# A change to a kernel

A Trainium2 kernel in raw Bass. Each change is traced through the code before it is run; then its result is given, and at the end why.

## The inputs

The reference program's inputs, by name, type and shape:

~~~text
L0_attn_hidden_states: float32 [1, 1024, 256]
L0_attn_ln1_w: float32 [256]
L0_attn_W_in: float32 [256, 770]
L0_attn_conv_w: float32 [4, 512]
L0_attn_conv_b: float32 [512]
L0_attn_dt_bias: float32 [2]
L0_attn_A_log: float32 [2]
L0_attn_D: float32 [2]
L0_attn_norm_w: float32 [256]
L0_attn_W_out: float32 [256, 256]
L0_attn_ln2_w: float32 [256]
L0_attn_w1: float32 [256, 1024]
L0_attn_w3: float32 [256, 1024]
L0_attn_w2: float32 [1024, 256]
L0_ffn_factors: float32 [8, 256, 256]
L0_ffn_bias: float32 [256]
L1_attn_W_Q: float32 [32, 256, 64]
L1_attn_W_K: float32 [8, 256, 64]
L1_attn_W_V: float32 [8, 256, 64]
L1_attn_W_O: float32 [8, 64, 256]
L1_ffn_gate_w: float32 [8, 256]
L1_ffn_w1: float32 [8, 704, 256]
L1_ffn_w3: float32 [8, 704, 256]
L1_ffn_w2: float32 [8, 256, 704]
~~~

## The kernel

This version passes the check below. Parts that the changes do not touch are left out, as marked.

~~~python
from contextlib import ExitStack
import numpy as np
import concourse.bass as bass
from concourse import mybir
F32 = mybir.dt.float32
F32R = mybir.dt.float32r
BF16 = mybir.dt.bfloat16
I32 = mybir.dt.int32
U32 = mybir.dt.uint32
ALU = mybir.AluOpType
ACT = mybir.ActivationFunctionType
AX_X = mybir.AxisListType.X
P = 128
T = 1024
TT = T // P
D = 256
KD = D // P
GT = 4
GROUPS = TT // GT
GW = GT * P
# ... lines 21 to 28 left out
HEADS = 8
DH = 64
QH = 32 // HEADS
QKV = HEADS * DH
QB = QKV // P
E = 8
I = 704
IH = I // 2
IB = (I + P - 1) // P
ILAST = I - (IB - 1) * P
# ... lines 39 to 45 left out
C_IDENT, C_LE, C_GT, C_LT, C_ONES, C_NEGS, C_NEGA, C_IOTA = 0, 128, 256, 384, 512, 640, 768, 896
C_TOKEN = C_IOTA + 24
N_CONST = C_TOKEN + TT + 1
def build(nc, x_in, small_in, const_in, w_in, w_out, f_w13, f_w2, factors, ffn_bias, wq, wk, wv, wo,
          gate, m_w1, m_w3, m_w2, m_w2t, out):
    slots_in = nc.dram_tensor("expert_in", [SLOT_TILES * P, SLOT_W], F32, kind="Internal").ap()
    with ExitStack() as ctx:
        def sb(name, cols, dt=F32):
            return ctx.enter_context(nc.sbuf_tensor(name, [P, cols], dt))
        def sem(name):
            return ctx.enter_context(nc.semaphore(name))
        def view(tensor, start, *dims):
            n = int(np.prod(dims))
            a = tensor[:, start:start + n]
            if len(dims) == 2:
                return a.rearrange("p (a b) -> p a b", a=dims[0])
            if len(dims) == 3:
                return a.rearrange("p (a b c) -> p a b c", a=dims[0], b=dims[1])
            return a
        def overlay(name, below, cols):
            with ExitStack() as scope:
                if below:
                    scope.enter_context(nc.sbuf_tensor(name + "_below", [P, below], F32))
# ... lines 69 to 74 stand in the diff
                 for name, below in (("qkv_w_hi", WQ_AT + KD * QKV), ("qkv_w_lo", FAC_AT + KD * D))]
        hT_lo = view(overlay("hT_lo", WQ_AT + QH * KD * QKV + KD * T, KD * T), 0, KD, T)
        A_AT = WQ_AT + QH * KD * QKV + 2 * KD * T
        ffn_a = [view(overlay(name, A_AT + i * FB * GW, FB * GW), 0, FB, GW) for i, name in enumerate(("ffn_a_hi", "ffn_a_lo"))]
        early = sb("early", 2 * E * KD * I)
        k_lo = view(overlay("k_lo", QB * T, QB * T), 0, QB, T)
        fw13_split = [view(overlay(name, below, 2 * KD * FF), 0, 2 * KD, FF)
                      for name, below in (("ffn_w_hi", E * IB * D - 2 * KD * FF), ("ffn_w_lo", 0))]
        fw2_split = [view(overlay(name, below, FB * D), 0, FB, D)
                     for name, below in (("ffn_w2_hi", 2 * KD * FF + FB * D), ("ffn_w2_lo", 2 * KD * FF))]
        mid = sb("mid", E * IB * D)
        at = 0
        win_sb = view(early, at, KD, N_IN); at += FAC_AT
        fac_sb = view(early, at, RANK, KD * D); at += RANK * KD * D
        wq_sb = view(early, at, QH, KD * QKV); at += QH * KD * QKV
        zs = view(early, at, KD, T); kv_at = at; at += KD * T
        yg = view(early, at, KD, T); at += KD * T
        xpad = view(early, at, CONV_BLOCKS, T + TAPS - 1)
        at += CONV_BLOCKS * (T + TAPS - 1)
        cv = view(early, at, CONV_BLOCKS, T)
        at += CONV_BLOCKS * T
        assert at <= 2 * E * KD * I
# ... lines 97 to 102 stand in the diff
        fw13 = mid[:, at:at + 2 * KD * FF].rearrange("p (w k n) -> p w k n", w=2, k=KD); at += 2 * KD * FF
        fw2 = view(mid, at, FB, D); at += FB * D
        wout_sb = view(mid, at, KD, D); at += KD * D
        tok = view(mid, at, 2, 2 * P); at += 4 * P
        ddx = view(mid, at, 2, H_SSD * P); at += 4 * P
        ramp = view(mid, at, 2, H_SSD * P); at += 4 * P
        decays = view(mid, at, 2, 4 * P); at += 8 * P
        mt = view(mid, at, 2, H_SSD * P); at += 4 * P
        ce = view(mid, at, 2, H_SSD * P); at += 4 * P
        sq = view(mid, at, 2, H_SSD * P); at += 4 * P
        state = view(mid, at, 2, H_SSD, P); at += 2 * H_SSD * P
        assert at <= E * IB * D
        qT = view(mid, 0, QB, T)
        v_sb = view(mid, 2 * QB * T, TT, QKV)
        ew2 = view(mid, 0, E, IB * D)
        q_hi, q_lo = (view(overlay(name, 5120 + i * QB * P, QB * P), 0, QB, P) for i, name in enumerate(("q_hi", "q_lo")))
        work = sb("work", 7 * 1024)
        wo_sb = view(work, 6144, QB, D)
# ... lines 121 to 123 left out
        eg = view(work, at, 2, IH); at += I
        ea = view(work, at, 2, I); at += 2 * I
# ... lines 126 to 129 left out
        ident, le_m, gt_m, lt_m, ones = (cst[:, c:c + P] for c in (C_IDENT, C_LE, C_GT, C_LT, C_ONES))
# ... lines 131 to 149 left out
        nmax = sb("nmax", TT * HEADS)
        psums = sb("psums", TT * HEADS)
        pinv = sb("pinv", TT * HEADS)
# ... lines 153 to 157 left out
        base_e = view(dts_t, 0, TT + 1, E)
# ... lines 159 to 174 left out
        with nc.sbuf_tensor("rows", [P, 2 * TT * D + KD * T + TT * SLOT_W], F32) as rows_t:
# ... lines 176 to 181 left out
        zT = view(hT_t, 1024, QB, P)
        routed_T = view(hT_t, 1536, 2, KD * P)
        probs = [work[:, b * 1024:(b + 1) * 1024] for b in range(3)] + [hT_t[:, 0:1024]]
        pT = [work[:, 3072:4096], work[:, 4096:5120], xn_t[:, 0:1024], xn_t[:, 1024:2048]]
        split_t = sb("split", 4 * KD * I, F32R)
        split_w = [[view(split_t, (w * 2 + part) * KD * I, KD, I) for part in range(2)] for w in range(2)]
        xsT_t = sb("xsT", 4 * D, F32R)
        xsT = [[view(xsT_t, (2 * part + b) * D, KD, P) for b in range(2)] for part in range(2)]
        ps = ctx.enter_context(nc.psum_tensor("ps", [P, 8, 512], F32))
# ... lines 191 to 196 left out
        s_e13, s_e2 = sem("expert_w13_loaded"), sem("expert_w2_loaded")
# ... lines 198 to 200 left out
        s_var, s_rstd, s_hh, s_tr, s_hT = (sem(n) for n in (
            "variance", "rstd", "normalised", "transposed", "feature_major"))
# ... lines 203 to 210 left out
            "y_sum", "state_sum", "state", "y_gated", "y_squared", "square_sum"))
        s_yv, s_yr = sem("y_variance"), sem("y_rstd")
        s_wn = sem("wout_scaled")
        s_mo, s_r2 = sem("mixer_out"), sem("mixer_residual")
        s_xr = sem("x_plus_residual")
        s_gu, s_sg, s_fa, s_fo, s_x1 = (sem(n) for n in (
            "ffn_gate_up", "ffn_silu", "ffn_act", "ffn_out", "x1"))
        s_fsum, s_wqsum = sem("factors_summed"), sem("wq_summed")
        s_xb, s_mx, s_x2 = sem("x_plus_bias"), sem("mixing"), sem("x2")
        s_qkv, s_qa, s_qd = sem("qkv"), sem("qkv_scalar"), sem("qkv_vector")
# ... lines 221 to 227 stand in the diff
        s_slots, s_scat, s_table, s_dest = sem("slots"), sem("scattered"), sem("tile_table"), sem("destinations")
        s_now, s_idle = sem("slot_tails_ready"), sem("pool_waited")
        s_xs = [sem(f"slot_tile_loaded{b}") for b in range(2)]
        s_ext, s_exT, s_eg, s_eu, s_esg, s_ea = (sem(n) for n in (
            "slot_tile_transposed", "slot_tile_T", "expert_gate", "expert_up", "expert_silu", "expert_act"))
        s_eat, s_eaa, s_ead, s_ey, s_eyc = (sem(n) for n in (
            "act_transposed", "act_T_scalar", "act_T_vector", "expert_y", "expert_y_copied"))
        s_eys = sem("expert_y_scattered")
        s_xhi, s_eid = sem("slot_tile_hi"), sem("tile_experts")
        s_hTlo, s_fwhi, s_fwlo = sem("feature_major_lo"), sem("ffn_w_hi"), sem("ffn_w_lo")
# ... lines 238 to 250 left out
        def vector_fills(q):
            return sum(is_k(i) or i % 2 == 1 for i in range(q + 1))
        def qv_dst(q):
            g, j = divmod(q, 12)
            if j < 4:
                return qT[:, j, g * GW:(g + 1) * GW], float(DH) ** -0.5
            return v_sb[:, g * GT + j - 8, :], 1.0
        PAIRS = HEADS // 2
        STEPS = TT * PAIRS
        def k_parts(q):
# ... lines 261 to 266 stand in the diff
        def score_row(u):
            at = score_banks(u)
            return ps[:, at:at + 2, :].rearrange("p a b -> p (a b)")[:, 0:(u // HEADS + 1) * P]
        block = ctx.enter_context(nc.Block())
        PH_MIX, PH_FFN, PH_FAC, PH_ATT, PH_MOE = range(5)
        NORMS = [(PH_MIX, 0), (PH_MIX, 1), (PH_FFN, 0), (PH_FFN, 1), (PH_FAC, 0), (PH_ATT, 0), (PH_FAC, 1), (PH_ATT, 1)]
        def norms_to(ph, g):
            return NORMS.index((ph, g)) + 1
        def mixer_bank(t):
            return ps[:, 3 + t // 2, (t % 2) * D:(t % 2 + 1) * D]
        def mixing_bank(t):
            at = (t % 2) * D
            return ps[:, 2 + t // 2 if t < GT else (t - GT) // 2, at:at + D]
# ... lines 280 to 283 left out
        def _(sp):
            xv = x_in.rearrange("(t p) d -> p t d", p=P)
            for g in range(GROUPS):
                sp.dma_start(x[:, g * GT:(g + 1) * GT, :], xv[:, g * GT:(g + 1) * GT, :]).then_inc(s_x[g], 16)
# ... lines 288 to 294 left out
            sp.dma_start(gate_sb, gate).then_inc(s_gate, 16)
            sp.wait_ge(s_pad, 1)
            for e in range(E):
                sp.dma_start(slots_in[e * T:(e + 1) * T, :].rearrange("(t p) w -> p t w", p=P),
                             pad[:, :].unsqueeze(1).broadcast_to([P, TT, SLOT_W])).then_inc(s_padded, 16)
            sp.dma_start(slots_in[E * T:, :], pad[:, :]).then_inc(s_padded, 16)
            sp.wait_ge(s_r2, TT)
            for dst, w in zip(qkv_src[1:], (wk, wv)):
                sp.dma_start(dst, w.rearrange("p k n -> p (k n)")).then_inc(s_kv, 16)
            sp.wait_ge(s_x1, TT)
# ... lines 305 to 311 stand in the diff
                sp.dma_start(ew3[:, e], m_w3[:, e]).then_inc(s_e13, 16)
            sp.dma_start(out[T:, :], pad[:, 0:D]).then_inc(s_out, 16)
# ... lines 314 to 320 stand in the diff
            sp.wait_ge(s_sc, TT * HEADS)
# ... lines 322 to 327 stand in the diff
            sp.dma_start(mid[0:ILAST, :].rearrange("p (e r) -> p e r", e=E)[:, :, (IB - 1) * D:],
                         m_w2t).then_inc(s_e2, 16)
            sp.wait_ge(s_x3, TT)
            sp.dma_start(out[(TT - 1) * P:T, :], x[:, TT - 1, :]).then_inc(s_out, 16)
            def load_slots(i, b):
                tile = nc.sync.value_load(region[0:1, bass.ds(i, 1)], min_val=0, max_val=SLOT_TILES - 1)
                sp.dma_start(xs[:, b], slots_in[bass.ts(tile, P), :]).then_inc(s_xs[b], 16)
            sp.wait_ge(s_table, 1)
            sp.wait_ge(s_scat, TOP * TT * 16)
            for b in range(2):
# ... lines 338 to 348 left out
        def _(pool):
            n_pool = [0]
            def link(ins):
                n_pool[0] += 1
                ins.then_inc(s_pool, 1)
                pool.wait_ge(s_pool, n_pool[0])
# ... lines 355 to 362 left out
            def along(a):
                return a.unsqueeze(2).broadcast_to([P, H_SSD, P])
            def rstds(ph, g):
                pool.wait_ge(s_var, norms_to(ph, g))
                c = slice(g * GT, (g + 1) * GT)
# ... lines 368 to 377 left out
            for r in range(1, RANK):
                link(nc.gpsimd.tensor_tensor(fac_sb[:, 0], fac_sb[:, 0], fac_sb[:, r], ALU.add))
            nc.gpsimd.tensor_scalar(fac_sb[:, 0], fac_sb[:, 0], float(1.0 / np.sqrt(RANK)), None,
                                    ALU.mult).then_inc(s_fsum, 1)
            for c in range(TT):
# ... lines 383 to 387 left out
                nc.gpsimd.tensor_tensor(by_head(ramp[:, b]), le_m.unsqueeze(1).broadcast_to([P, H_SSD, P]),
# ... lines 389 to 395 left out
                if c < TT - 1:
                    nc.gpsimd.tensor_tensor(by_head(ddx[:, b]), tok[:, b, 0:P].unsqueeze(1).broadcast_to([P, H_SSD, P]),
# ... lines 398 to 408 left out
            for t in range(TT):
                pool.wait_ge(s_r2, t + 1)
                nc.gpsimd.tensor_tensor(x[:, t, :], x[:, t, :], xn[:, t, :], ALU.add).then_inc(s_xr, 1)
            pool.wait_ge(s_wq, 16)
            for r in range(1, QH):
                ins = nc.gpsimd.tensor_tensor(wq_sb[:, 0], wq_sb[:, 0], wq_sb[:, r], ALU.add)
# ... lines 415 to 418 left out
            for g in range(GROUPS):
                rstds(PH_FAC, g)
                for t in range(g * GT, (g + 1) * GT):
                    pool.wait_ge(s_hh, GT * (norms_to(PH_FAC, g) - 1) + t % GT + 1)
                    nc.gpsimd.tensor_tensor(x[:, t, :], x[:, t, :], bias_sb[:, :], ALU.add).then_inc(s_xb, 1)
                rstds(PH_ATT, g)
            def split_queries(m):
                i, pair = divmod(m, PAIRS)
                if m >= PAIRS:
                    pool.wait_ge(s_sc, 2 * (m - PAIRS) + 2)
                q = qT[:, pair, i * P:(i + 1) * P]
                nc.gpsimd.tensor_copy(q_hi[:, pair, :], q).then_inc(s_qhi, 1)
                pool.wait_ge(s_qhi, m + 1)
                nc.gpsimd.tensor_tensor(q_lo[:, pair, :], q, q_hi[:, pair, :].bitcast(F32),
# ... lines 433 to 435 left out
            pool.wait_ge(s_qa, scalar_fills(QB - 1))
            pool.wait_ge(s_qd, vector_fills(QB - 1))
            for m in range(HEADS // 2):
                split_queries(m)
            for i in range(TT + 2):
                if i + 1 < TT:
                    for pair in range(2):
                        split_queries((i + 1) * HEADS // 2 + pair)
                if i >= 2:
                    t = i - 2
                    pool.wait_ge(s_slots, t + 1)
# ... lines 447 to 456 left out
                if i + 1 < TT:
                    if i >= 2:
                        pool.wait_ge(s_scat, (i - 1) * TOP * 16)
                    for pair in range(2, 4):
                        split_queries((i + 1) * HEADS // 2 + pair)
            def return_rows(i, b, first=False):
# ... lines 463 to 467 left out
                nc.gpsimd.indirect_dma_start(
                    out=out, out_offset=bass.IndirectOffsetOnAxis(ap=dest_now[:, b:b + 1], axis=0),
                    in_=ey[:, b], in_offset=None, compute_op=ALU.add).then_inc(s_eys, 16)
# ... lines 471 to 478 left out
        def _(act):
            n_act = [0]
            def link(ins):
                n_act[0] += 1
                ins.then_inc(s_act, 1)
                act.wait_ge(s_act, n_act[0])
            def feature_major(ph, g, scale_col=None):
                act.wait_ge(s_tr, norms_to(ph, g))
                for k in range(KD):
                    dst = (hT_hi if ph in (PH_FFN, PH_ATT) else hT)[:, k, g * GW:(g + 1) * GW]
                    if scale_col is None:
                        last = nc.scalar.copy(dst, ps[:, k, :])
# ... lines 491 to 498 left out
            nc.scalar.activation(psums[:, 0:1], mhalf[:, 0:1], ACT.Copy)
# ... lines 500 to 502 left out
            def projected(q):
# ... lines 504 to 508 left out
                else:
                    c = fb - 2
                    nc.scalar.copy(xpad[:, c, TAPS - 1 + g * GW:TAPS - 1 + (g + 1) * GW], bank)
# ... lines 512 to 541 left out
            def chunk(c):
# ... lines 543 to 546 left out
                nc.scalar.copy(tok[:, b], ps[:, 0, 0:2 * P]).then_inc(s_tok, 1)
# ... lines 548 to 558 left out
            for f in range(FB):
                c = slice(f * P, (f + 1) * P)
                nc.scalar.copy(fw13_split[0][:, :, c], w13[:, :, c]).then_inc(s_fwhi, 1)
            act.wait_ge(s_mo, TT)
            nc.scalar.copy(fw2_split[0], fw2).then_inc(s_f2hi, 1)
            feature_major(PH_FFN, 0, C_LN2)
            def act_hi(q):
                act.wait_ge(s_fa, q + 1)
                nc.scalar.copy(ffn_a[0][:, q % FB, :], ffn_act[q % 2]).then_inc(s_ahi, 1)
            for q in range(GROUPS * FB):
                if FB + 2 <= q < FB + 5:
# ... lines 570 to 573 left out
                    nc.scalar.copy(qkv_w[0][:, q - FB - 2, :], qkv_src[q - FB - 2]).then_inc(s_pwhi, 1)
# ... lines 575 to 586 left out
            for q in range(FILLS):
# ... lines 588 to 591 left out
                if is_k(q):
                    act.wait_ge(s_qkv, q + 1)
                    nc.scalar.copy(k_parts(q)[0], ps[:, 2 + q % 6, :]).then_inc(s_qa, 1)
                elif q % 2 == 0:
                    act.wait_ge(s_qkv, q + 1)
                    dst, scale = qv_dst(q)
                    nc.scalar.activation(dst, ps[:, 2 + q % 6, :], ACT.Copy, scale=scale).then_inc(s_qa, 1)
            def attend(u):
                i, n = divmod(u, HEADS)
                w = (i + 1) * P
                act.wait_ge(s_max, u + 1)
                if u >= 4:
                    act.wait_ge(s_pt, u - 3)
# ... lines 605 to 621 stand in the diff
                    act.wait_ge(s_lg, i - 1)
                nc.scalar.copy(routed_T[:, i % 2], ps[:, 6 + i % 2, 0:D]).then_inc(s_rTc, 1)
            def logits_exp(i):
# ... lines 625 to 645 stand in the diff
                nc.scalar.activation(eg, ps[:, 0:2, 0:IH], ACT.Silu).then_inc(s_esg, 1)
            def expert_aT(i, b):
                act.wait_ge(s_eat, i + 1)
                nc.scalar.copy(eaT[:, b, 0:4, :].rearrange("p a b -> p (a b)"), ps[:, 4, :]).then_inc(s_eaa, 1)
            def expert_y(i, b, first=False):
                act.wait_ge(s_ey, i + 1)
                act.wait_ge(s_now, i + 1)
                if not first:
                    act.wait_ge(s_eys, 16 * (i - 1))
                nc.scalar.activation(ey[:, b], ps[:, 6, 0:D], ACT.Copy, scale=w_now[:, b:b + 1]).then_inc(s_eyc, 1)
            def weights_hi(e, w):
                nc.scalar.copy(split_w[w][0].rearrange("p k n -> p (k n)").unsqueeze(1),
                               (ew1, ew3)[w][:, bass.ds(e, 1), :]).then_inc(s_whi[w], 1)
            def expert_of(i):
                return nc.scalar.value_load(eid[0:1, bass.ds(i, 1)], min_val=0, max_val=E - 1)
            def slot_tile_hi(i, b):
                act.wait_ge(s_ext, i + 1)
                nc.scalar.copy(xsT[0][b], ps[:, 7, 0:D].rearrange("p (k t) -> p k t", k=KD)).then_inc(s_xhi, 1)
            def next_weights(i, first=False):
# ... lines 665 to 672 left out
                nc.scalar.copy(idle_act[:, 0:1], mhalf[:, 0:1])
                weights_hi(e, 1)
            act.wait_ge(s_eid, 1)
            act.wait_ge(s_e13, 2 * E * 16)
            act.wait_ge(s_out, (TT + 1) * 16)
            act.wait_ge(s_lg, TT)
            nc.scalar.copy(idle_act[:, 1:2], mhalf[:, 0:1])
# ... lines 680 to 702 left out
        def _(dve):
            n_dve = [0]
            def link(ins):
                n_dve[0] += 1
                ins.then_inc(s_dve, 1)
                dve.wait_ge(s_dve, n_dve[0])
            V = nc.vector
            def variances(ph, src, g, given=0):
                for t in range(g * GT + given, (g + 1) * GT):
                    if ph == PH_FFN:
                        dve.wait_ge(s_r2, t + 1)
                    elif ph == PH_FAC:
                        dve.wait_ge(s_x1, t + 1)
                    elif ph == PH_ATT:
# ... lines 717 to 719 left out
                for t in range(g * GT, (g + 1) * GT):
                    ins = V.bn_aggr(mv[:, t, :], stats[:, t, :])
                link(ins)
                c = slice(g * GT, (g + 1) * GT)
                if ph == PH_FFN:
                    link(V.tensor_tensor(veps2[:, c], mv[:, c, 0], mv[:, c, 0], ALU.mult))
                    V.scalar_tensor_tensor(veps[:, c], mv[:, c, 1], EPS, veps2[:, c], ALU.add,
                                           ALU.add).then_inc(s_var, 1)
                else:
                    V.tensor_scalar(veps[:, c], mv[:, c, 1], EPS, None, ALU.add).then_inc(s_var, 1)
            def normalise(ph, src, g):
                dve.wait_ge(s_rstd, norms_to(ph, g))
                for t in range(g * GT, (g + 1) * GT):
# ... lines 733 to 743 left out
            for g in range(GROUPS):
                c = slice(g * GT, (g + 1) * GT)
# ... lines 746 to 748 left out
                V.tensor_scalar(veps2[:, c], veps2[:, c], EPS, None, ALU.add).then_inc(s_var2, 1)
                dve.wait_ge(s_rstd2, g + 1)
                link(V.tensor_tensor(rstd2[:, c], rstd2[:, c], rstd[:, c], ALU.mult))
                for t in range(g * GT, (g + 1) * GT):
# ... lines 753 to 758 left out
            V.tensor_copy(ident_b[:, :], ident)
# ... lines 760 to 767 left out
            def row(c):
                return small[:, c:c + H_SSD].unsqueeze(1).broadcast_to([P, TT, H_SSD])
            dve.wait_ge(s_dtp, 1)
            link(V.tensor_tensor(dts[6], ps[:, 6, 64:64 + TT * H_SSD].rearrange("p (t h) -> p t h", h=H_SSD),
                                 row(C_DTB), ALU.add))
            V.scalar_tensor_tensor(dts_t[:, 48:64], dts_t[:, 96:112], -1.0, dts_t[:, 96:112], ALU.mult,
                                   ALU.min).then_inc(s_dtv, 1)
            def convolve(g):
                dve.wait_ge(s_evac, (g + 1) * CONV_BLOCKS)
                for k in range(TAPS - 1):
                    for c in range(CONV_BLOCKS):
# ... lines 779 to 781 left out
                        V.scalar_tensor_tensor(a, xpad[:, c, k + g * GW:k + (g + 1) * GW],
                                               small[:, C_CONVW + 4 * c + k:C_CONVW + 4 * c + k + 1], a,
                                               ALU.mult, ALU.add).then_inc(s_conv, 1)
            convolve(0)
            dve.wait_ge(s_dta, 1)
            V.tensor_scalar(dts[4], dts[3], 1.0, None, ALU.add).then_inc(s_dtv, 1)
            dve.wait_ge(s_dtv, 2)
            link(V.tensor_scalar(dts[7], dts[4], -1.0, None, ALU.add))
            link(V.tensor_scalar(dts[8], dts[7], 0.0, None, ALU.is_equal))
            link(V.tensor_tensor(dts[7], dts[7], dts[8], ALU.add))
            link(V.reciprocal(dts[9], dts[7]))
            dve.wait_ge(s_dta, 3)
            link(V.tensor_tensor(dts[9], dts[9], dts[5], ALU.mult))
            link(V.tensor_tensor(dts[9], dts[9], dts[8], ALU.add))
            link(V.tensor_tensor(dts[9], dts[9], dts[3], ALU.mult))
            V.scalar_tensor_tensor(dts_t[:, 0:16], dts_t[:, 96:112], 0.0, dts_t[:, 144:160], ALU.max,
                                   ALU.add).then_inc(s_dtv, 1)
            dve.wait_ge(s_dtv, 3)
            link(V.tensor_scalar(ea_log[:, :], ea_log[:, :], -1.0, None, ALU.mult))
            V.tensor_tensor(dts[1], dts[0], ea_log[:, :].unsqueeze(1).broadcast_to([P, TT, H_SSD]),
# ... lines 802 to 817 left out
            for c in range(TT):
                b = c % 2
                if c < TT - 1:
                    masked(c + 1)
                    dve.wait_ge(s_st, c + 1)
                    for h in range(H_SSD):
                        if c == 0:
                            last = V.tensor_copy(state[:, 1, h], ps[:, 5, h * P:(h + 1) * P])
                        else:
                            dve.wait_ge(s_state, c)
                            last = V.scalar_tensor_tensor(state[:, 1 - b, h], state[:, b, h], dec[:, 1, c, h:h + 1],
                                                          ps[:, 5, h * P:(h + 1) * P], ALU.mult, ALU.add)
                    last.then_inc(s_state, 1)
                dve.wait_ge(s_y, c + 1)
                for h in range(H_SSD):
                    ins = V.scalar_tensor_tensor(
                        yg[:, h, c * P:(c + 1) * P], cv[:, 0, c * P:(c + 1) * P], small[:, C_D + h:C_D + h + 1],
                        ps[:, 3 + b, h * P:(h + 1) * P], ALU.mult, ALU.add)
# ... lines 836 to 839 left out
            V.tensor_scalar(veps2[:, :], ps[:, 7, 0:TT], 1.0 / D, EPS, ALU.mult, ALU.add).then_inc(s_yv, 1)
            dve.wait_ge(s_yr, 1)
            def mixer_residual(t):
                dve.wait_ge(s_mo, t - t % 2 + 2)
                V.scalar_tensor_tensor(xn[:, t, :], mixer_bank(t), rstd2[:, t:t + 1], xn[:, t, :],
                                       ALU.mult, ALU.add).then_inc(s_r2, 1)
            def feature_major_lo(ph, g):
                dve.wait_ge(s_hT, norms_to(ph, g))
                c = slice(g * GW, (g + 1) * GW)
# ... lines 849 to 856 left out
            def ffn_w_lo(f):
                dve.wait_ge(s_fwhi, f + 1)
                c = slice(f * P, (f + 1) * P)
# ... lines 860 to 885 left out
            def ffn_residual(tiles):
                for t in tiles:
                    dve.wait_ge(s_fo, t + 1)
                    dve.wait_ge(s_xr, t + 1)
                    V.tensor_tensor(x[:, t, :], x[:, t, :], ps[:, 6 + t % 2, 0:D], ALU.add).then_inc(s_x1, 1)
            def mixing_residual(tiles):
                for t in tiles:
                    dve.wait_ge(s_mx, t - t % 2 + 2)
                    dve.wait_ge(s_xb, t + 1)
                    V.tensor_tensor(x[:, t, :], x[:, t, :], mixing_bank(t), ALU.add).then_inc(s_x2, 1)
            for t in range(GT):
# ... lines 897 to 900 left out
            variances(PH_FFN, xn, 0, given=GT - 1)
            for t in range(GT, TT):
# ... lines 903 to 911 left out
            ffn_residual(range(GT))
# ... lines 913 to 915 left out
            ffn_residual(range(GT, TT - 2))
            mixing_residual(range(GT))
# ... lines 918 to 924 left out
            for q in range(FILLS):
                if q == 4:
                    mixing_residual(range(GT, TT))
# ... lines 928 to 931 left out
                    feature_major_lo(PH_ATT, 1)
                if is_k(q):
                    dve.wait_ge(s_qa, scalar_fills(q))
                    hi, lo = k_parts(q)
                    V.tensor_tensor(lo, ps[:, 2 + q % 6, :], hi.bitcast(F32), ALU.subtract).then_inc(s_qd, 1)
                elif q % 2:
                    dve.wait_ge(s_qkv, q + 1)
                    dst, scale = qv_dst(q)
                    V.tensor_scalar(dst, ps[:, 2 + q % 6, :], scale, None, ALU.mult).then_inc(s_qd, 1)
# ... lines 941 to 953 stand in the diff
            iota_e = iota[:, 0:E].unsqueeze(1).broadcast_to([P, TOP, E])
            def route_variance(t):
                dve.wait_ge(s_x3, t + 1)
                link(V.bn_stats(stats[:, t, :], x[:, t, :]))
                link(V.bn_aggr(mv[:, t, :], stats[:, t, :]))
                V.tensor_scalar(veps[:, t:t + 1], mv[:, t, 1:2], EPS, None, ALU.add).then_inc(s_var, 1)
            def route_normalise(t):
                dve.wait_ge(s_rstd, GROUPS * PH_MOE + t + 1)
                V.tensor_scalar(hh[:, t, :], x[:, t, :], mv[:, t, 0:1], rstd[:, t:t + 1],
                                ALU.subtract, ALU.mult).then_inc(s_hh, 1)
            def route_max(t):
                dve.wait_ge(s_lg, t + 1)
                V.tensor_reduce(rs[0][:, t:t + 1], ps[:, 6 + t % 2, D:D + E], AX_X, ALU.max,
                                negate=True).then_inc(s_lmax, 1)
            def route_choice(t):
                dve.wait_ge(s_lexp, t + 1)
                link(V.reciprocal(rs[2][:, t:t + 1], rs[1][:, t:t + 1]))
                link(V.tensor_scalar(prob_e[:, t, :], prob_e[:, t, :], rs[2][:, t:t + 1], None, ALU.mult))
                link(V.max(top_v[:, t, :], prob_e[:, t, :]))
                link(V.max_index(top_i[:, t, :], top_v[:, t, :], prob_e[:, t, :]))
                link(V.tensor_copy(top_f[:, t, :], top_i[:, t, 0:TOP]))
                link(V.tensor_tensor(onehot[:, t], iota_e, top_f[:, t, :].unsqueeze(2).broadcast_to([P, TOP, E]),
                                     ALU.is_equal))
                V.tensor_tensor(chosen[:, t, :], onehot[:, t, 0, :], onehot[:, t, 1, :],
                                ALU.add).then_inc(s_chosen, 1)
            def route_tail(t):
                V.tensor_copy(slot_rows[:, t, D:D + 1], cst[:, C_TOKEN + t:C_TOKEN + t + 1])
                V.tensor_copy(slot_rows[:, t, D + 1:D + 2], top_f[:, t, 0:1])
                link(V.tensor_tensor(rs[3][:, t:t + 1], top_v[:, t, 0:1], top_v[:, t, 1:2], ALU.add))
                link(V.reciprocal(rs[4][:, t:t + 1], rs[3][:, t:t + 1]))
                V.tensor_scalar(slot_rows[:, t, D + 2:], top_v[:, t, 0:TOP], rs[4][:, t:t + 1], None, ALU.mult)
            def route_slots(t):
                dve.wait_ge(s_cnt, t + 1)
# ... lines 987 to 1018 stand in the diff
                                 rs[8].unsqueeze(1).broadcast_to([P, E, TT]), ALU.is_gt))
            link(V.tensor_reduce(rs[9], prob_e, AX_X, ALU.add))
            link(V.tensor_tensor_scan(rs[8], cst[:, C_ONES:C_ONES + E], rs[9], 0.0, ALU.mult, ALU.add))
            link(V.tensor_tensor(ecmp, iota.unsqueeze(2).broadcast_to([P, 24, E]),
                                 rs[8].unsqueeze(1).broadcast_to([P, 24, E]), ALU.is_ge))
            link(V.tensor_reduce(eid_f, ecmp, AX_X, ALU.add))
            link(V.tensor_tensor(ecmp, ecmp, rs[9].unsqueeze(1).broadcast_to([P, 24, E]), ALU.mult))
            first_tile = bias_sb[:, 192:216]
            link(V.tensor_reduce(first_tile, ecmp, AX_X, ALU.add))
            V.tensor_scalar(eid[:, :], eid_f, float(E - 1), None, ALU.min).then_inc(s_eid, 1)
            link(V.scalar_tensor_tensor(first_tile, eid_f, float(TT), first_tile, ALU.mult, ALU.subtract))
            link(V.tensor_tensor(first_tile, first_tile, iota, ALU.add))
# ... lines 1031 to 1046 left out
            def weights_lo(i, w, e):
                dve.wait_ge(s_whi[w], i + 1)
                hi, lo = (a.rearrange("p k n -> p (k n)").unsqueeze(1) for a in split_w[w])
                V.tensor_tensor(lo, (ew1, ew3)[w][:, bass.ds(e, 1), :], hi.bitcast(F32),
# ... lines 1051 to 1053 left out
            def slot_tails(i, b, first=False):
# ... lines 1055 to 1059 left out
                V.tensor_tensor(w_now[:, b:b + 1], w_first[:, now], w_second[:, now], ALU.add).then_inc(s_now, 1)
# ... lines 1061 to 1094 left out
        def _(pe):
            mm = nc.tensor.matmul
            def transposes(ph, g):
# ... lines 1098 to 1103 left out
                for t in range(g * GT, (g + 1) * GT):
                    pe.wait_ge(s_hh, GT * before + t % GT + 1)
                    for k in range(KD):
                        last = nc.tensor.transpose(ps[:, k, (t % GT) * P:(t % GT + 1) * P],
                                                   hh[:, t, k * P:(k + 1) * P], ident)
# ... lines 1109 to 1133 left out
            def front(c):
                cols = slice(c * P, (c + 1) * P)
# ... lines 1136 to 1138 left out
                if c in (0, GT):
                    pe.wait_ge(s_xbc, (c // GT + 1) * CONV_BLOCKS)
                if c >= 1:
                    pe.wait_ge(s_tok, c)
                for k in range(2):
                    last = nc.tensor.transpose(ps[:, 0, k * P:(k + 1) * P], cv[:, k, cols], ident)
# ... lines 1145 to 1193 left out
            def mixing(g):
                pe.wait_ge(s_fsum, 1)
                pe.wait_ge(s_hT, norms_to(PH_FAC, g))
                for t in range(g * GT, (g + 1) * GT):
# ... lines 1198 to 1203 left out
            for g in range(GROUPS):
# ... lines 1205 to 1221 left out
                for t in range(g * GT, (g + 1) * GT):
# ... lines 1223 to 1226 left out
                    if t % GT == 0:
                        pe.wait_ge(s_ahi, (g + 1) * FB)
                        pe.wait_ge(s_f2lo, 1)
                    for part, (pw, pa) in enumerate(W_PARTS):
                        if t % GT == 0 and pa:
                            pe.wait_ge(s_alo, (g + 1) * FB)
                        for f in range(FB):
                            last = mm(ps[:, 6 + t % 2, 0:D], ffn_a[pa][:, f, (t % GT) * P:(t % GT + 1) * P],
# ... lines 1235 to 1239 left out
            for q in range(GROUPS * 12):
                g, j = divmod(q, 12)
# ... lines 1242 to 1249 left out
                if q == 0:
                    pe.wait_ge(s_x2, GT)
# ... lines 1252 to 1259 left out
                for part, (pw, ph) in enumerate(W_PARTS):
                    if j == 0 and ph:
                        pe.wait_ge(s_hTlo, GROUPS + g + 1)
                    for k in range(KD):
# ... lines 1264 to 1268 left out
                        else:
                            t = g * GT + j - 8
# ... lines 1271 to 1273 left out
            pe.wait_ge(s_qa, scalar_fills(FILLS - GT - 1))
            pe.wait_ge(s_qd, vector_fills(FILLS - GT - 1))
            def scores(m):
                i, pair = divmod(m, PAIRS)
                if i >= GT:
                    pe.wait_ge(s_pr, 2 * m)
                elif m >= 2:
                    pe.wait_ge(s_pr, 2 * (m - 1))
                pe.wait_ge(s_qs, m + 1)
                banks = [score_banks(2 * m + h) for h in range(2)]
                diag, c = i // GT, (i % GT) * P
                for h in range(2):
                    mm(ps[:, banks[h] + diag, c:c + P], ident_b[:, :], neg_a[:, :], start=True, stop=True, skip_group_check=True)
                for part, (q, k) in enumerate(((q_hi, k_hi), (q_lo, k_hi), (q_hi, k_lo))):
                    for a in range(diag + 1):
                        w = min((i + 1) * P - a * 512, 512)
                        for h in range(2):
                            half = slice(h * DH, (h + 1) * DH)
                            last = mm(ps[:, banks[h] + a, 0:w], q[half, pair, :], k[half, pair, a * 512:a * 512 + w],
                                      start=(part == 0 and a < diag), stop=(part == 2), skip_group_check=True)
                            if part == 2 and a == diag:
# ... lines 1295 to 1312 stand in the diff
                        last = mm(ps[h * DH:(h + 1) * DH, 6 + i % 2, pair * P:(pair + 1) * P],
# ... lines 1314 to 1319 stand in the diff
                    last = mm(ps[:, 6 + i % 2, 0:D], zT[:, c, :], wo_sb[:, c, :], start=(c == 0), stop=(c == QB - 1))
                last.then_inc(s_ao, 1)
            pe.wait_ge(s_wo, 16)
            def route_transposed(i):
                pe.wait_ge(s_hh, TT * PH_MOE + i + 1)
                for k in range(KD):
                    last = nc.tensor.transpose(ps[:, 6 + i % 2, k * P:(k + 1) * P], hh[:, i, k * P:(k + 1) * P], ident)
                last.then_inc(s_rT, 1)
            def route_logits(i):
                pe.wait_ge(s_rTc, i + 1)
                for k in range(KD):
                    last = mm(ps[:, 6 + i % 2, D:D + E], routed_T[:, i % 2, k * P:(k + 1) * P], gate_sb[:, k, :],
                              start=(k == 0), stop=(k == KD - 1))
                last.then_inc(s_lg, 1)
            def route_counts(i):
                pe.wait_ge(s_chosen, i + 1)
# ... lines 1336 to 1362 stand in the diff
                    last = nc.tensor.transpose(ps[:, 7, k * P:(k + 1) * P], xs[:, b, k * P:(k + 1) * P], ident)
                last.then_inc(s_ext, 1)
            def expert_up(i, b):
                pe.wait_ge(s_exT, i + 1)
                for w, done in enumerate((s_eg, s_eu)):
                    pe.wait_ge(s_wlo[w], i + 1)
                    for a in range(2):
                        for k in range(KD):
                            for px, pw in PARTS:
                                last = mm(ps[:, 2 * w + a, 0:IH], xsT[px][b][:, k, :],
# ... lines 1373 to 1375 left out
            def expert_aT(i, b):
                pe.wait_ge(s_ea, i + 1)
                for c in range(IB):
                    w = min(P, I - c * P)
                    last = nc.tensor.transpose(ps[0:w, 4 + c // 4, (c % 4) * P:(c % 4 + 1) * P],
                                               ea[:, b, c * P:c * P + w], ident)
                last.then_inc(s_eat, 1)
            def expert_down(i, b, first=False):
# ... lines 1384 to 1389 left out
                for c in range(IB):
                    w = min(P, I - c * P)
                    last = mm(ps[:, 6, 0:D], eaT[0:w, b, c, :], we[0:w, c, :], start=(c == 0), stop=(c == IB - 1))
                last.then_inc(s_ey, 1)
            pe.wait_ge(s_e13, 2 * E * 16)
# ... lines 1395 to 1430 left out
def kernel(**inputs):
# ... lines 1432 to 1438 left out
    small = np.concatenate(
# ... lines 1440 to 1442 left out
        + [np.broadcast_to(a[n][None, :], (P, H_SSD)) for n in ("L0_attn_dt_bias", "L0_attn_A_log", "L0_attn_D")],
        axis=1)
    heads_q = a["L1_attn_W_Q"].reshape(HEADS, QH, KD, P, DH).transpose(3, 1, 2, 0, 4).reshape(P, QH, KD * QKV)
    def heads(w):
        return w.reshape(HEADS, KD, P, DH).transpose(2, 1, 0, 3).reshape(P, KD, QKV)
    def expert_up(w):
        return w.transpose(2, 0, 1).reshape(KD, P, E, I).transpose(1, 2, 0, 3).reshape(P, E, KD * I)
    w2 = a["L1_ffn_w2"].transpose(0, 2, 1)
    full = (IB - 1) * P
    data = {
# ... lines 1453 to 1460 left out
        "ffn_bias": np.broadcast_to(a["L0_ffn_bias"][None, :], (P, D)),
# ... lines 1462 to 1467 left out
        "m_w3": expert_up(a["L1_ffn_w3"]),
# ... lines 1469 to 1481 left out
~~~

## The check

Each version is built for the chip and then run in the instruction-level simulator with its race detector on. The run must end, and the outputs must be finite and agree with the reference within bounds. A version can fail by a data race, a semaphore race, a deadlock, NaN or inf, wrong values, a read of memory that it has not written, or a refusal by the build. The simulator fills memory that was never written with NaN and refuses most reads of bytes that still belong to an earlier tile. The race detector takes semaphore waits and drains, with what follows from them, as order. Queue order serves between TensorE's matmuls and transposes, except in the row-tile case below; on another engine it does not order a compute instruction's write after an earlier compute instruction's read, whatever the distance. It also counts as data races, when nothing orders them, two engines on one PSUM bank and 32-partition quadrant, reads included; two matmuls from different row tiles of one tiling mode into one bank and quadrant; and two Pool instructions in which different Q7 cores both read or both write the same 16 partitions, the cores being counted from each operand's start partition. A wait on an engine's compute instruction covers its earlier compute instructions. Most reads of SBUF or PSUM bytes last written under another tensor's name are refused, padding included.

## Change 1, to the kernel above

~~~diff
--- before.py
+++ after.py
@@ -69,6 +69,7 @@
                 return scope.enter_context(nc.sbuf_tensor(name, [P, cols], F32R))
         K_AT = 2 * E * KD * I - QB * T
         k_hi = view(overlay("k_hi", K_AT, QB * T), 0, QB, T)
+        R_AT = K_AT - 2 * QB * P
         FAC_AT = -(-KD * N_IN // 8) * 8
         WQ_AT = FAC_AT + RANK * KD * D
         qkv_w = [view(overlay(name, below, 3 * KD * QKV), 0, 3, KD * QKV)
@@ -97,6 +98,8 @@
         mixed_w = view(early, FAC_AT, KD, D)
         ffn_act = [early[:, i * GW:(i + 1) * GW] for i in range(2)]
         qkv_src = [early[:, c:c + KD * QKV] for c in (WQ_AT, kv_at, kv_at + KD * QKV)]
+        inv_rows = early[:, R_AT:R_AT + QB * P]
+        inv_cols = early[:, R_AT + QB * P:K_AT]
         ew1 = view(early, 0, E, KD * I)
         ew3 = view(early, E * KD * I, E, KD * I)
         at = 0
@@ -221,7 +224,8 @@
         s_qhi, s_qs = sem("q_hi"), sem("q_split")
         s_sc, s_max, s_pr, s_pt, s_pT, s_pv = (sem(n) for n in (
             "scores", "row_max", "exponentials", "probs_transposed", "pT", "attended"))
-        s_pinv, s_pn = sem("sum_reciprocal"), sem("probs_normalised")
+        s_pinv, s_inv_tr, s_inv = sem("sum_reciprocal"), sem("reciprocals_transposed"), sem("reciprocal_rows")
+        s_pTv, s_cnt_read = sem("pT_vector"), sem("counts_read")
         s_zT, s_ao, s_x3 = sem("zT"), sem("attn_out"), sem("x3")
         s_rT, s_rTc, s_lg, s_lmax, s_lexp, s_chosen, s_cnt = (sem(n) for n in (
             "routed_transposed", "routed_T", "logits", "logit_max", "logit_exp", "chosen", "counts"))
@@ -261,6 +265,9 @@
             g, j = divmod(q, 12)
             c = slice(g * GW, (g + 1) * GW)
             return k_hi[:, j - 4, c], k_lo[:, j - 4, c]
+        WIDE = GT * HEADS
+        def pT_banks(u):
+            return 4 if u >= WIDE else 4 + u % 2
         def score_banks(u):
             m, h = divmod(u, 2)
             return 2 * h if m // PAIRS >= GT else 2 * (m % 2) + h
@@ -305,7 +312,8 @@
             sp.dma_start(wo_sb, wo.rearrange("(c p) n -> p c n", p=P)).then_inc(s_wo, 16)
             sp.wait_ge(s_qa, scalar_fills(FILLS - 1))
             sp.wait_ge(s_qd, vector_fills(FILLS - 1))
-            early_w3 = (K_AT - E * KD * I) // (KD * I)
+            early_w3 = (R_AT - E * KD * I) // (KD * I)
+            below_k = -(-(K_AT - E * KD * I) // (KD * I))
             for e in range(E):
                 sp.dma_start(ew1[:, e], m_w1[:, e]).then_inc(s_e13, 16)
             for e in range(early_w3):
@@ -314,7 +322,7 @@
             for t in range(TT - 1):
                 sp.wait_ge(s_x3, t + 1)
                 sp.dma_start(out[t * P:(t + 1) * P, :], x[:, t, :]).then_inc(s_out, 16)
-            for e in range(early_w3, E):
+            for e in range(below_k, E):
                 pairs_over = -(-(E * KD * I + (e + 1) * KD * I - K_AT) // T)
                 sp.wait_ge(s_sc, (TT - 1) * HEADS + 2 * min(pairs_over, PAIRS))
                 sp.dma_start(ew3[:, e], m_w3[:, e]).then_inc(s_e13, 16)
@@ -322,6 +330,9 @@
             below_v = 2 * QB * T // (IB * D)
             for e in range(below_v):
                 sp.dma_start(ew2[:, e, 0:(IB - 1) * D], m_w2[:, e]).then_inc(s_e2, 16)
+            sp.wait_ge(s_zT, TT)
+            for e in range(early_w3, below_k):
+                sp.dma_start(ew3[:, e], m_w3[:, e]).then_inc(s_e13, 16)
             sp.wait_ge(s_pv, TT * HEADS // 2)
             for e in range(below_v, E):
                 sp.dma_start(ew2[:, e, 0:(IB - 1) * D], m_w2[:, e]).then_inc(s_e2, 16)
@@ -605,17 +616,16 @@
                 nc.scalar.activation(probs[u % 4][:, 0:w], score_row(u), ACT.Exp, bias=nmax[:, u:u + 1],
                                      accum_out=psums[:, u:u + 1]).then_inc(s_pr, 1)
             def probs_feature_major(u):
-                w = (u // HEADS + 1) * P
+                w = min((u // HEADS + 1) * P, 512)
                 act.wait_ge(s_pt, u + 1)
                 if u >= 4:
                     act.wait_ge(s_pv, u // 2 - 1)
-                nc.scalar.copy(pT[u % 4][:, 0:w],
-                               ps[:, 4:6, :].rearrange("p a b -> p (a b)")[:, 0:w]).then_inc(s_pT, 1)
-            def z_feature_major(i):
-                act.wait_ge(s_pv, (i + 1) * HEADS // 2)
+                nc.scalar.copy(pT[u % 4][:, 0:w], ps[:, pT_banks(u), 0:w]).then_inc(s_pT, 1)
+            def reciprocal_rows(i):
+                act.wait_ge(s_inv_tr, i + 1)
                 if i >= 1:
-                    act.wait_ge(s_ao, i)
-                nc.scalar.copy(zT.rearrange("p a b -> p (a b)"), ps[:, 6 + i % 2, :]).then_inc(s_zT, 1)
+                    act.wait_ge(s_zT, i)
+                nc.scalar.copy(inv_rows, ps[:, 6 + (i + 1) % 2, :]).then_inc(s_inv, 1)
             def routed_feature_major(i):
                 act.wait_ge(s_rT, i + 1)
                 if i >= 2:
@@ -625,21 +635,25 @@
                 act.wait_ge(s_lmax, i + 1)
                 nc.scalar.activation(prob_e[:, i, :], ps[:, 6 + i % 2, D:D + E], ACT.Exp, bias=rs[0][:, i:i + 1],
                                      accum_out=rs[1][:, i:i + 1]).then_inc(s_lexp, 1)
-            for m in range(STEPS + 7):
+            for m in range(STEPS + 6):
                 i, rel = divmod(m, PAIRS)
-                if rel == 2 and 1 <= i <= TT:
-                    z_feature_major(i - 1)
+                wide = 2 * m > WIDE
+                if rel == 1 and i >= 2:
+                    logits_exp(i - 2)
                 if 1 <= m <= STEPS:
                     probs_feature_major(2 * m - 2)
+                if rel == 2 and 1 <= i <= TT:
+                    reciprocal_rows(i - 1)
                 if rel == 0 and i >= 2:
                     routed_feature_major(i - 2)
-                if rel == 1 and i >= 2:
-                    logits_exp(i - 2)
+                if wide and m <= STEPS:
+                    probs_feature_major(2 * m - 1)
                 if m < STEPS:
                     attend(2 * m)
+                if 1 <= m and not wide:
+                    probs_feature_major(2 * m - 1)
+                if m < STEPS:
                     attend(2 * m + 1)
-                if 1 <= m <= STEPS:
-                    probs_feature_major(2 * m - 1)
             def expert_silu(i):
                 act.wait_ge(s_eg, i + 1)
                 act.wait_ge(s_ea, i)
@@ -941,13 +955,26 @@
             def row_max(u):
                 dve.wait_ge(s_sc, u + 1)
                 V.tensor_reduce(nmax[:, u:u + 1], score_row(u), AX_X, ALU.max, negate=True).then_inc(s_max, 1)
-            def normalised(u):
-                w = (u // HEADS + 1) * P
-                dve.wait_ge(s_pr, u + 1)
-                V.reciprocal(pinv[:, u:u + 1], psums[:, u:u + 1]).then_inc(s_pinv, 1)
-                dve.wait_ge(s_pinv, u + 1)
-                V.tensor_scalar(probs[u % 4][:, 0:w], probs[u % 4][:, 0:w], pinv[:, u:u + 1], None,
-                                ALU.mult).then_inc(s_pn, 1)
+            def probs_feature_major(u):
+                w = (u // HEADS + 1) * P - 512
+                dve.wait_ge(s_pt, u + 1)
+                dve.wait_ge(s_pv, u // 2 - 1)
+                V.tensor_copy(pT[u % 4][:, 512:512 + w], ps[:, 5, 0:w]).then_inc(s_pTv, 1)
+            def reciprocals(i):
+                dve.wait_ge(s_pr, (i + 1) * HEADS)
+                c = slice(i * HEADS, (i + 1) * HEADS)
+                if i >= 1:
+                    dve.wait_ge(s_inv_tr, i)
+                link(V.reciprocal(pinv[:, c], psums[:, c]))
+                V.tensor_copy(inv_cols.rearrange("p (n d) -> p n d", n=HEADS),
+                              pinv[:, c].unsqueeze(2).broadcast_to([P, HEADS, DH])).then_inc(s_pinv, 1)
+            def attended_normalised(i):
+                dve.wait_ge(s_inv, i + 1)
+                dve.wait_ge(s_pv, (i + 1) * PAIRS)
+                if i >= 1:
+                    dve.wait_ge(s_ao, i)
+                V.tensor_tensor(zT.rearrange("p a b -> p (a b)"), ps[:, 6 + i % 2, :], inv_rows,
+                                ALU.mult).then_inc(s_zT, 1)
             def add_attention(i):
                 dve.wait_ge(s_ao, i + 1)
                 V.tensor_tensor(x[:, i, :], x[:, i, :], ps[:, 6 + i % 2, 0:D], ALU.add).then_inc(s_x3, 1)
@@ -987,32 +1014,39 @@
                 before = ps[:, 6 + t % 2, D + E:D + 2 * E]
                 totals = ps[:, 6 + t % 2, D + 2 * E:D + 3 * E]
                 V.tensor_tensor(rank_e[:, t, :], base_e[:, t, :], before, ALU.add)
-                link(V.tensor_tensor(base_e[:, t + 1, :], base_e[:, t, :], totals, ALU.add))
+                V.tensor_tensor(base_e[:, t + 1, :], base_e[:, t, :], totals, ALU.add).then_inc(s_cnt_read, 1)
+                dve.wait_ge(s_cnt_read, t + 1)
                 link(V.tensor_tensor(slot_e[:, t], onehot[:, t],
                                      rank_e[:, t, :].unsqueeze(1).broadcast_to([P, TOP, E]), ALU.mult))
                 link(V.tensor_reduce(slot_f[:, t, :], slot_e[:, t], AX_X, ALU.add))
                 V.tensor_copy(slot_i[:, t, :], slot_f[:, t, :]).then_inc(s_slots, 1)
             link(V.tensor_scalar(base_e[:, 0, :], iota[:, 0:E], float(T), None, ALU.mult))
-            for m in range(STEPS + 7):
+            for m in range(STEPS + 6):
                 i, rel = divmod(m, PAIRS)
-                if rel == 2 and i >= 2:
-                    route_slots(i - 2)
+                wide = WIDE < 2 * m <= 2 * STEPS
+                if wide:
+                    probs_feature_major(2 * m - 2)
+                if rel == 0 and i >= 2:
+                    route_normalise(i - 2)
                 if rel == 1 and i >= 2:
-                    route_max(i - 2)
-                if 1 <= m <= STEPS:
-                    normalised(2 * m - 2)
-                    normalised(2 * m - 1)
+                    route_choice(i - 2)
+                if m < STEPS:
+                    row_max(2 * m)
+                    row_max(2 * m + 1)
+                if wide:
+                    probs_feature_major(2 * m - 1)
+                if rel == 0 and 1 <= i <= TT:
+                    reciprocals(i - 1)
+                if rel == 2 and 1 <= i <= TT:
+                    attended_normalised(i - 1)
                 if rel == 3 and 1 <= i <= TT:
                     add_attention(i - 1)
                     route_variance(i - 1)
-                if m < STEPS:
-                    row_max(2 * m)
-                    row_max(2 * m + 1)
-                if rel == 3 and 1 <= i <= TT:
-                    route_normalise(i - 1)
+                if rel == 0 and i >= 2:
+                    route_max(i - 2)
                 if rel == 1 and i >= 2:
-                    route_choice(i - 2)
                     route_tail(i - 2)
+                    route_slots(i - 2)
             link(V.tensor_scalar(rs[8], iota[:, 0:E], float(P), None, ALU.mult))
             link(V.scalar_tensor_tensor(rs[9], iota[:, 0:E], -float(T), base_e[:, TT, :], ALU.mult, ALU.add))
             link(V.tensor_tensor(prob_e, rs[9].unsqueeze(2).broadcast_to([P, E, TT]),
@@ -1295,18 +1329,24 @@
                                 last.then_inc(s_sc, 1)
             def probs_transposed(u):
                 i, n = divmod(u, HEADS)
-                pe.wait_ge(s_pn, u + 1)
-                if u >= 1:
+                pe.wait_ge(s_pr, u + 1)
+                if u >= WIDE:
                     pe.wait_ge(s_pT, u)
+                    if u > WIDE:
+                        pe.wait_ge(s_pTv, u - WIDE)
+                elif u >= 2:
+                    pe.wait_ge(s_pT, u - 1)
                 for j in range(i + 1):
-                    last = nc.tensor.transpose(ps[:, 4 + j // 4, (j % 4) * P:(j % 4 + 1) * P],
+                    last = nc.tensor.transpose(ps[:, pT_banks(u) + j // 4, (j % 4) * P:(j % 4 + 1) * P],
                                                probs[u % 4][:, j * P:(j + 1) * P], ident)
                 last.then_inc(s_pt, 1)
             def attended(m):
-                i, pair = divmod(m, HEADS // 2)
+                i, pair = divmod(m, PAIRS)
                 pe.wait_ge(s_pT, 2 * m + 2)
-                if pair == 0 and i >= 2:
-                    pe.wait_ge(s_slots, i - 1)
+                if 2 * m >= WIDE:
+                    pe.wait_ge(s_pTv, 2 * m + 2 - WIDE)
+                if pair == 0 and i >= 1:
+                    pe.wait_ge(s_inv, i)
                 for j in range(i + 1):
                     for h in range(2):
                         n = 2 * pair + h
@@ -1314,6 +1354,14 @@
                                   v_sb[:, j, n * DH:(n + 1) * DH], pT[(2 * m + h) % 4][:, j * P:(j + 1) * P],
                                   start=(j == 0), stop=(j == i))
                 last.then_inc(s_pv, 1)
+            def reciprocals_transposed(i):
+                pe.wait_ge(s_pinv, i + 1)
+                if i >= 1:
+                    pe.wait_ge(s_cnt_read, i)
+                for pair in range(PAIRS):
+                    last = nc.tensor.transpose(ps[:, 6 + (i + 1) % 2, pair * P:(pair + 1) * P],
+                                               inv_cols[:, pair * P:(pair + 1) * P], ident)
+                last.then_inc(s_inv_tr, 1)
             def attention_out(i):
                 pe.wait_ge(s_zT, i + 1)
                 for c in range(QB):
@@ -1336,27 +1384,31 @@
                 mm(ps[:, 6 + i % 2, D + E:D + 2 * E], lt_m, chosen[:, i, :], start=True, stop=True)
                 mm(ps[:, 6 + i % 2, D + 2 * E:D + 3 * E], ones, chosen[:, i, :], start=True, stop=True).then_inc(s_cnt, 1)
             pe.wait_ge(s_gate, 32)
-            for m in range(STEPS + 7):
+            for m in range(STEPS + 6):
                 i, rel = divmod(m, PAIRS)
                 if m < STEPS:
                     scores(m)
                 if m == 1:
                     pe.wait_ge(s_qa, scalar_fills(FILLS - 1))
                     pe.wait_ge(s_qd, vector_fills(FILLS - 1))
-                if 1 <= m <= STEPS:
-                    probs_transposed(2 * m - 2)
+                if rel == 2 and 1 <= i <= TT:
+                    reciprocals_transposed(i - 1)
+                if rel == 3 and 1 <= i <= TT:
+                    attention_out(i - 1)
                 if rel == 0 and i >= 2:
                     route_transposed(i - 2)
+                if 1 <= m <= WIDE // 2:
+                    probs_transposed(2 * m - 2)
+                if 1 <= m <= STEPS:
+                    probs_transposed(2 * m - 1)
+                if rel == 1 and i >= 2:
+                    route_counts(i - 2)
                 if 2 <= m <= STEPS + 1:
                     attended(m - 2)
-                if 1 <= m <= STEPS:
-                    probs_transposed(2 * m - 1)
-                if rel == 2 and 1 <= i <= TT:
-                    attention_out(i - 1)
                 if rel == 0 and i >= 2:
                     route_logits(i - 2)
-                if rel == 1 and i >= 2:
-                    route_counts(i - 2)
+                if WIDE // 2 <= m < STEPS:
+                    probs_transposed(2 * m)
             def expert_x(i, b):
                 pe.wait_ge(s_xs[b], 8 * (i - b) + 16)
                 for k in range(KD):
~~~

### Trace

1. Hunks in order.
 - R_AT = K_AT - 1024 (QB=4, P=128); `inv_rows` and `inv_cols` are 512-column views of `early` just below k_hi.
 - Semaphores: s_pn goes; s_inv_tr, s_inv, s_pTv, s_cnt_read come.
 - WIDE = 32; `pT_banks(u)` gives 4 for u >= 32, else 4 + u%2.
 - SP: early_w3 is bounded by R_AT; experts early_w3..below_k load after s_zT >= 8.
 - Act: pT copy limited to 512 columns; `reciprocal_rows` replaces `z_feature_major`; loop reordered, STEPS+6.
 - DVE: `probs_feature_major` copies bank 5; `reciprocals` and `attended_normalised` are new; `route_slots` increments s_cnt_read; loop reordered.
 - PE: waits of `probs_transposed` and `attended` change; `reciprocals_transposed` is new; loop reordered.

2. Space and loads. I=704, KD=2, KD*I=1408, E*KD*I=11264, early=22528. K_AT=22528-4096=18432; R_AT=17408. early_w3=(17408-11264)//1408=6144//1408=4. below_k=ceil(7168/1408)=6. Expert 4 spans 16896..18304 and expert 5 18304..19712, so expert 5 crosses K_AT into k_hi. It waits s_zT>=8, which follows s_pv>=32 and hence all scores. Expert 4 covers R_AT onward; s_zT 8 follows the last read of inv_rows. inv_cols is last read by the transpose behind s_inv_tr 8, then s_inv 8, then s_zT. Experts 6 and 7 keep the s_sc wait. Total 2*8 loads of 16 on s_e13 is unchanged: 8+4+2+2. The loads close.

3. Which earlier data lies at 17408..18432? The early layout: win, fac, wq, zs, yg, xpad, cv. The offset of cv depends on omitted constants. The qkv sources begin at WQ_AT and kv_at; the first inv_cols write follows the s_pr 8 wait, after all projections fed q and k. Overlays hT_lo and ffn_a start at WQ_AT + QH*KD*QKV + ..., with QH*KD*QKV=4*1024=4096, KD*T=2048. Those are other names over early bytes; inv rows are written in full before being read, so stale names do not matter: `inv_cols` has 8*64=512 columns, `inv_rows` 512. The readers of the overlays (hT_lo in projections) finish before s_qkv's last count, which the fills wait on; row_max follows s_sc, which PE issues after them. Ordered.

4. Normalisation order of values. zT[p, pair, c] needs 1/sum of query c and head 2*pair + p//64. inv_cols[q, n*64+d]=pinv[q,n]; the transpose of columns pair*128.. gives row p = head 2*pair+p//64, column q. It is multiplied with bank 6+i%2, laid out the same. The values are right, and both operands are F32. One PSUM input and one SBUF input: legal.

5. Bank 6+(i+1)%2 for reciprocals_transposed(i) at step 4(i+1)+2. The bank held tile i-1: z, attention_out, routed_T, logits, counts. `attended` for tile i+1 writes that same bank: attended(m-2) with pair 0 of tile i+1 occurs at step 4(i+1)+2, later in the same step, after `pe.wait_ge(s_inv, i)` with its i replaced by i+1, so Act's copy of the rows of tile i is done. The order in step 4(i+1)+2 on PE is scores, reciprocals_transposed(i), probs_transposed, attended. Readers of tile i-1 in the bank: route_max, logits_exp, route_slots; PE waits s_cnt_read >= i, i.e. route_slots(i-1), which runs on DVE at step 4(i+1)+1. It follows route_choice, logits_exp and max of tile i-1. Is routed_feature_major's read ordered? route_logits waits on s_rTc. add_attention of i-1 precedes routing through s_x3. Closed.

6. Bank 6+i%2 at attention_out(i), step 4(i+1)+3. It overwrites columns 0..255 of the z bank after s_zT i+1, so DVE has read it. Meanwhile the Act copy of inv rows touches the other bank; tile i+1's attended uses the other bank. attended of the last pair of tile i runs at step 4i+3+2=4(i+1)+1, before. Then route_transposed(i) at step 4(i+2) writes columns 0..255, waiting s_hh for tile i, after normalisation and s_x3, so add_attention has read. route_logits, then route_counts at step 4(i+2)+1. `attended` for tile i+1 meanwhile is in the other bank. route_max (DVE) and logits_exp (Act) both read bank 6+i%2: logits_exp waits s_lmax. route_counts waits s_chosen, after s_lexp. Closed. `start=True` on counts clears bits only after the logits are stopped.

7. Can DVE's reads of bank 6+i%2 meet Act's? attended_normalised waits s_inv i+1; Act's read was of the other bank. Act routed_feature_major(i) reads after s_rT, and DVE add_attention precedes that. No clash.

8. Banks 4 and 5. For u<32: even u bank 4, odd u bank 5, with PE waiting s_pT u-1, meaning copies 0..u-2 done. Act copies in order 2m-2, 2m-1. Transposes of u=32: bank 4 and 5, wait s_pT 32, all earlier copies done. For u>32: s_pT u and s_pTv u-32, both banks free. Act reads bank 4 only, DVE bank 5 only: for u=32, w=(5)*128-512=128. Different banks. A transpose of u writes both banks; s_pt is on the last transpose. Closed.

9. probs slots. attend(u) waits s_pt u-3, so transpose u-4 has read probs[u%4]. pT slot: Act waits s_pv u//2-1; for u=4 that is 1, attended(0), covering u 0 and 1. For DVE u=32: s_pv 15 covers u up to 29, slot of u=28 free. pT[u%4] columns 512.. are written by DVE and 0..511 by Act: disjoint.

10. pT overlaps. pT[0]=work[3072:4096], pT[2]=xn_t[0:1024], probs[3]=hT_t[0:1024]; zT at hT_t 1024..1536, routed_T 1536..2048. wo at work 6144. No change there. zT's write by DVE waits s_ao i; PE reads done. s_zT i on Act for inv_rows: reciprocal_rows(i) waits s_zT i, DVE's read of inv_rows for tile i-1. DVE rewriting inv_cols waits s_inv_tr i; pinv columns are fresh per tile.

11. DVE WAR within an engine: inv_cols rewritten after PE reads only; zT's writer order has PE between. base_e is added into t+1 with s_cnt_read waited; rank_e's write, the instruction before, is covered by the wait. route_tail's slot_rows writes are unwaited, but route_slots then links, with s_cnt_read covering earlier ones; s_slots covers them for Pool. route_choice links precede route_tail, though the last `chosen` op has no wait; it reads onehot, and route_slots reads onehot linked already. In route_normalise(i-2) at rel 0, mv was linked and veps goes through s_rstd.

12. Deadlock at narrow steps. Step m: PE scores(m), transposes 2m-2, 2m-1, attended(m-2). scores(m) waits s_pr 2(m-1) for i<4, s_pr 2m for i>=4. Act at step m narrow: copy 2m-2, attend 2m, copy 2m-1, attend 2m+1. Copy 2m-2 waits s_pt 2m-1, which PE issues after scores(m) and after s_pr 2m-1, done in the prior step. Transpose 2m-1 waits s_pr 2m and s_pT 2m-2, prior step. Copy 2m-2 waits s_pv m-2, attended(m-3), prior step. attend(2m) waits s_max 2m+1, DVE after s_sc 2m+1. Does attend(2m+1) wait s_pt 2m-2? Yes, earlier. Good.

13. Wide steps, m=17: PE: scores(17) waits s_pr 34. At step 16 PE: scores(16) needs s_pr 32; transposes 30, 31 (m<=16), attended(14), then probs_transposed(32) needing s_pr 33 and s_pT 32. Act step 16: 2m=32 is not >32, so narrow: copy 30, attend 32, copy 31, attend 33. s_pT 32 comes after transpose 31. No cycle. Step 17: transpose 33 waits s_pT 33 and s_pTv 1; Act copy 32, then copy 33, then attend 34, 35. DVE: copy 32 first, row_max 34, 35, copy 33. scores(17) does not depend on them. Copy 32 waits s_pv 15, attended(14), issued at step 16. Copy 33 waits s_pv 15. attended(15) at step 17 waits s_pT 32: fine. Then transpose 34 waits s_pr 35, s_pT 34, s_pTv 2: Act attend 34 waits s_max 35, and DVE row_max 34 precedes its copy 33. attend 34 waits s_pt 31. No cycle.

14. Tile-boundary dependencies, step 4(i+1)=rel 0: DVE row_max, then reciprocals(i) needs s_pr 8(i+1), from attend at step 4i+3. Step rel 2: PE reciprocals_transposed(i) precedes the step's transposes; it waits s_pinv (rel 0) and s_cnt_read i (DVE rel 1, route_slots(i-1), needing s_cnt from PE rel 1). DVE at rel 1: copy, route_choice needs s_lexp: Act rel 1 logits_exp first, needing s_lmax from DVE rel 0, needing s_lg from PE rel 0 end. PE rel 0: route_logits follows attended, needs s_rTc from Act rel 0 after copy 2m-2, needing transpose 2m-2, which in the narrow case is earlier in the same step after route_transposed. route_transposed waits s_hh, DVE route_normalise at rel 0 after copy 2m-2, needing s_pt from the prior step. Pool's s_rstd or Act's depends on omitted lines. DVE row_max at rel 0 follows route_normalise and needs only scores. PE rel 1: route_counts before attended waits s_chosen: DVE route_choice comes before row_max there. Its Act logits_exp is first in the step. DVE copy 2m-2 is satisfied by the prior step. Closed.

15. Act rel 2 `reciprocal_rows(i-1)` sits after copy 2m-2. Narrow: copy waits transpose 2m-2, after reciprocals_transposed. It waits s_zT of the previous tile, done at an earlier rel 2. DVE rel 2: copies, row_max, copy 2m-1, attended_normalised waits s_inv and s_pv 4i; attended of the tile's last pair was at rel 1. DVE copy 2m-1 needs transpose 2m-1, needing Act copy 2m-2: earlier. PE attended at rel 2 waits s_inv: Act. PE rel 3 attention_out waits s_zT from rel 2; DVE add_attention rel 3 follows. Closed.

16. Tail: steps STEPS=32 to 37. i=8: rel 0 m=32 to rel 3 m=35; i=9: m=36, 37 cover rel 0 and 1, with routing of tile 7 at rel 0/1. STEPS+6=38 is enough. In step 32 PE does transpose 63 (62 done at step 31 as 2m with m=31), attended(30); step 33 attended(31). The wide DVE flag includes 2m=64. Act's wide copies at m=32 too. Counts: s_pTv 32, s_pT 64.

17. Pool's side. split_queries waits s_sc; q_hi is reused per tile. Pool at i waits s_slots t+1 with t=i-2, before split_queries of tile i+1 pairs 2,3. Scores for tile i+1 pair 2 at step 4(i+1)+2 on PE; route_slots(i-2) runs at step 4i+1, earlier. Then s_scat is waited, already needed before. route_slots(i-2) needs PE only to step 4i+1, so no cycle.

18. Score banks with DVE/Act: row_max(u) and attend exchange through s_max; scores for i>=4 wait s_pr 2m; i<4 wait 2(m-1). At i=4, m=16 waits s_pr 32: fine. Removed s_slots wait in `attended` is replaced by s_cnt_read i inside reciprocals_transposed, which covers the bank's last reader. For tile i=1, attended into bank 7 waits s_inv 1. Tile 0 into bank 6 relies on s_qa and s_qd at m==1. reciprocals_transposed(0) writes bank 7 at step 6, after that wait. probs_transposed(0) into bank 4 also follows it.

19. Row tiles: the attended matmuls write ps[h*64...] as column tiles, with full-row contraction, unchanged. The scores use half row tiles into distinct banks per h; the full 128-row mask precedes. The new transposes are full tiles.

20. The wait semaphores s_pTv, s_cnt_read, s_inv, s_inv_tr each have one incrementing engine. s_zT moved wholly to DVE. `pinv` link in reciprocals precedes its reader. Forecast: no fault found. The riskiest new access is the transpose of reciprocals into the other tile's PSUM bank, closed by `pe.wait_ge(s_cnt_read, i)` and, for the following attended, `pe.wait_ge(s_inv, i)`. What stays unseen is the s_rstd path and Pool's omitted waits.

Verdict before the run: it passes the check (chance of passing: 77 in 100).

### Result

The version passed the check. It also gave the right result on a Trainium2 chip.

## Why change 1 passed

A near version failed with a data race:

~~~text
RaceCondition: Single-core race (core 0)
READ(rows) without proper synchronization with prior op WRITE(rows) which is DVE instruction #357, but this READ is only synchronized with DVE instructions through #356. The current op is SDMA packets on SWDGE queue 0 (qPoolDynamic) engines 0,1,2,3,4,5,6,7,8,9,10,11,12,13,14,15 (#0 on engine 0).
Prior Instruction I-2342 : DVE TensorCopy out=[dt.float32@rows_set+6400:[[8224, 128], [1, 1]]] in=[dt.float32@cst_set+920:[[929, 128], [1, 1]]] 
[cut]
~~~

From that version to this one:

~~~diff
--- before.py
+++ after.py
@@ -1046,6 +1046,6 @@
                     route_max(i - 2)
                 if rel == 1 and i >= 2:
+                    route_tail(i - 2)
                     route_slots(i - 2)
-                    route_tail(i - 2)
             link(V.tensor_scalar(rs[8], iota[:, 0:E], float(P), None, ALU.mult))
             link(V.scalar_tensor_tensor(rs[9], iota[:, 0:E], -float(T), base_e[:, TT, :], ALU.mult, ALU.add))
~~~

The change moves `route_slots(i - 2)` up from rel 2 to rel 1, where `route_tail(i - 2)` already stands. The order of those two calls is what could most easily break. `route_tail` writes `slot_rows` columns D, D + 1 and onward, and its last instruction, the `V.tensor_scalar(slot_rows[:, t, D + 2:], ...)`, increments nothing. Its only publication to Pool is the later `V.tensor_copy(slot_i[:, t, :], slot_f[:, t, :]).then_inc(s_slots, 1)`, which Pool meets with `pool.wait_ge(s_slots, t + 1)`. The rule comes from the check's text: a wait on an engine's compute instruction covers its earlier compute instructions, not later ones.

The near version calls `route_slots` first. Its message names DVE #357, a TensorCopy from `cst` offset 920 = C_TOKEN to `rows` offset 6400. That is 2*8*256 + 2*1024 + 256, the token column of tile 0 if `slot_rows` follows the other parts of `rows`, so #357 is the first instruction of `route_tail(0)`. The read, on the Pool DMA queue, is synchronised only through #356, which is then the increment ending `route_slots(0)`. The reader is likely the slot scatter; its line is left out and the message is cut. The kernel before the change was protected by calling the tail at rel 1 and the slots at rel 2. What the near version does on a chip is not run.

The trace in hindsight. The forecast was right. Step 11 decided it: `route_tail`'s writes are unwaited, but `route_slots` follows and s_slots covers them for Pool. The near version's race is what that order prevents. Recounted and right: 17408, 4 and 6 in step 2, the wait values of steps 12 and 13, and the 38 steps of step 16. Step 20 ranked the PSUM bank of the reciprocal transposes as riskier; its closing lines hold. Steps 3, 14 and 17 rested partly on left-out lines (the place of the early overlays, the s_rstd path, Pool's waits). The pass settles those for the check, and the right result on a chip agrees.

To carry over. When calls that write a shared buffer are reordered on one engine, find the increment by which another engine's DMA learns of the writes, and check that every write still precedes the instruction that carries it.
